# A change to a kernel

A Trainium2 kernel in raw Bass. Each change is traced through the code before it is run; then its result is given, and at the end why.

## The inputs

From the reference program:

~~~python
kernel_name = 'mk_sandwich_d1_jaxref_r8_345f2d'
~~~

The reference program's inputs, by name, type and shape:

~~~text
L0_attn_x: float32 [4, 256, 256]
L0_attn_norm_w: float32 [256]
L0_attn_in_proj_w: float32 [1024, 256]
L0_attn_conv_w: float32 [512, 1, 4]
L0_attn_conv_b: float32 [512]
L0_attn_x_proj_w: float32 [33, 512]
L0_attn_dt_w: float32 [512, 1]
L0_attn_dt_b: float32 [512]
L0_attn_A_log: float32 [512, 16]
L0_attn_D_param: float32 [512]
L0_attn_out_proj_w: float32 [256, 512]
L0_ffn_router_weight: float32 [32, 256]
L0_ffn_e_bias: float32 [32]
L0_ffn_Wg: float32 [32, 176, 256]
L0_ffn_Wu: float32 [32, 176, 256]
L0_ffn_Wd: float32 [32, 256, 176]
L0_ffn_sWg: float32 [352, 256]
L0_ffn_sWu: float32 [352, 256]
L0_ffn_sWd: float32 [256, 352]
~~~

## The kernel

This version passes the check below. Parts that the changes do not touch are left out, as marked.

~~~python
from contextlib import ExitStack
import concourse.bass as bass
import numpy as np
from concourse import mybir
ALU = mybir.AluOpType
ACT = mybir.ActivationFunctionType
AX = mybir.AxisListType
F32 = mybir.dt.float32
F32R = mybir.dt.float32r
BF16 = mybir.dt.bfloat16
P = 128
BATCH, SEQ, D = 4, 256, 256
TOK = BATCH * SEQ
NT = TOK // P
HALF = 512
NH = TOK // HALF
TPH = NT // NH
KD = D // P
DI = 512
NQ = DI // P
NS = 16
KC = 4
NX = 2 * NS + 1
EPS = 1e-5
E, I, SI = 32, 176, 352
NG, TKG, TOPK = 8, 4, 8
GE = E // NG
SCALE = 2.5
NBS = (SI + P - 1) // P
NBE = E * I // P
assert NBE * P == E * I
NB = NBS + NBE
WB = 2 * KD * P + D
RING = 3
assert NBS == RING
LEAD = NH * NBS
TAIL = NB % RING
assert TAIL == 2
CW = 3 * E
GATE_BANK, UP_BANK, CW_BANK = (4, 7), 5, 6
SUM_PLACE = [(0, 0), (0, D), (2, 0), (2, D), (4, 0), (5, 0), (6, 0), (7, 0)]
OFF_NW = 0
OFF_CONV = OFF_NW + KD
OFF_CB = OFF_CONV + NQ * KC
OFF_XP = OFF_CB + NQ
OFF_DTW = OFF_XP + NQ * NX
OFF_DTB = OFF_DTW + NQ
OFF_AL = OFF_DTB + NQ
OFF_DP = OFF_AL + NQ * NS
OFF_RW = OFF_DP + NQ
NPAR = OFF_RW + KD * E
def build(nc, x, w_in, params, w_out, e_bias, w_moe, ident_d, sel_row_d, sel_c_d, sel_cw_d, out):
    with ExitStack() as ctx:
        def sb(name, shape, dt=F32):
            return ctx.enter_context(nc.sbuf_tensor(name, shape, dt))
        def sem(name):
            return ctx.enter_context(nc.semaphore(name))
        x_sb = sb("x_sb", [P, NT, D])
        x1 = sb("x1", [P, NT, D])
        wout = sb("wout", [P, NQ, D])
        par = sb("par", [P, NPAR])
        idn = sb("idn", [P, P])
        eb = sb("eb", [P, E])
        stats = sb("stats", [P, NT, 6])
        mv = sb("mv", [P, NT, 2])
        sd = sb("sd", [P, NT])
        rstd = sb("rstd", [P, NT])
        ssq = sb("ssq", [P, NT])
        rms = sb("rms", [P, NT])
        rrms = sb("rrms", [P, NT])
        a_sb = sb("a_sb", [P, NQ * NS])
        xc = sb("xc", [P, NQ, TOK])
        sz = sb("sz", [P, NQ, TOK])
        ddiag = sb("ddiag", [P, NQ, P])
        selrow = sb("selrow", [NX, P])
        selc = sb("selc", [3 * 2 * NS, NS, P], BF16)
        with ExitStack() as early:
            def sbe(name, shape, dt=F32):
                return early.enter_context(nc.sbuf_tensor(name, shape, dt))
            junk = sbe("junk", [P, D])
            xn = sbe("xn", [P, NT, D])
            cacc = sbe("cacc", [P, 2, TOK])
            gap = 2 * NS // 4 * TOK - (D + NT * D + 2 * TOK)
            sbe("gap", [P, gap])
            xnh = sbe("xnh", [P, KD, TOK], F32R)
            xnl = sbe("xnl", [P, KD, TOK], F32R)
            winh = sbe("winh", [P, KD, 2 * DI], F32R)
            winl = sbe("winl", [P, KD, 2 * DI], F32R)
            win = sbe("win", [P, KD, 2 * DI])
        with ExitStack() as scanning:
            def sbs(name, shape, dt=F32):
                return scanning.enter_context(nc.sbuf_tensor(name, shape, dt))
            bbc = sbs("bbc", [P, NS, TOK])
            xs = sbs("xs", [NX, TOK])
            xdt = sbs("xdt", [P, TOK])
            c3 = sbs("c3", [3 * 2 * NS, TOK], BF16)
            sp_abs = sbs("sp_abs", [P, TOK])
            sp_exp = sbs("sp_exp", [P, TOK])
            sp_w = sbs("sp_w", [P, TOK])
            sp_relu = sbs("sp_relu", [P, TOK])
            dt = sbs("dt", [P, 2, TOK])
            dtu = sbs("dtu", [P, 2, TOK])
            dbu = sbs("dbu", [P, 4, TOK])
            with ExitStack() as splitting:
                cmid = splitting.enter_context(nc.sbuf_tensor("cmid", [2 * NS, TOK], BF16))
                cres = splitting.enter_context(nc.sbuf_tensor("cres", [2 * NS, 2, TOK], F32))
            hs = sbs("hs", [P, 4, TOK])
        xn2 = sb("xn2", [P, NT, D])
        x2 = sb("x2", [P, NT, D])
# ... lines 110 to 128 left out
        ps = ctx.enter_context(nc.psum_tensor("ps", [P, 8, HALF], F32))
        def pair(k):
            return ps[:, 2 * k:2 * k + 2, :].rearrange("p a b -> p (a b)")
        b_scratch = nc.dram_tensor("b_scratch", [NS, TOK], F32, kind="Internal").ap()
        s_x = [sem(f"x_loaded{g}") for g in range(NH)]
        s_par = sem("params_loaded")
        s_id = sem("ident_loaded")
        s_win = sem("w_in_loaded")
        s_wout = sem("w_out_loaded")
        s_sel = sem("selectors_loaded")
# ... lines 139 to 142 left out
        dve_step = sem("dve_step")
        s_var = sem("variance_ready")
        s_sd = sem("deviation_ready")
        s_x1 = sem("x1_ready")
# ... lines 147 to 152 left out
        s_xnl = sem("xn_low_ready")
        s_winh = sem("w_in_high_ready")
        s_winl = sem("w_in_low_ready")
        s_inp = sem("in_proj_done")
        s_tap = sem("first_tap_ready")
# ... lines 158 to 160 left out
        s_xp = sem("x_proj_done")
        s_xs = sem("xs_ready")
        s_dtb = sem("dt_row_broadcast")
        s_xdt = sem("xdt_ready")
        s_c3 = sem("c_parts_ready")
        s_a = sem("a_ready")
        s_ea = sem("exp_a_log_ready")
        s_zero = sem("first_columns_zeroed")
        act_sp = sem("softplus_step")
# ... lines 170 to 201 left out
        s_d = sem("down_done")
        s_sg = sem("silu_gate_ready")
        s_m1 = sem("gated_ready")
        s_h = sem("h_ready")
        s_hh = sem("h_high_ready")
        s_hl = sem("h_low_ready")
        s_wld = [sem(f"expert_weights_loaded{k}") for k in range(RING)]
        s_wh = sem("w_high_ready")
        s_wl = sem("w_low_ready")
        s_acc = sem("sums_copied")
        s_tp3 = sem("sums_transposed")
        s_var4 = sem("variance4_ready")
        s_sd4 = sem("deviation4_ready")
        s_fin = sem("final_ready")
        block = ctx.enter_context(nc.Block())
        @block.sync
        def _(sp):
            xt = x.rearrange("b s d -> (b s) d").rearrange("(t p) d -> p t d", p=P)
            for g in range(NH):
                sp.dma_start(x_sb[:, g * TPH:(g + 1) * TPH, :], xt[:, g * TPH:(g + 1) * TPH, :]).then_inc(s_x[g], 16)
            sp.dma_start(idn[:], ident_d).then_inc(s_id, 16)
            sp.dma_start(par[:], params).then_inc(s_par, 16)
            sp.dma_start(win[:], w_in).then_inc(s_win, 16)
            sp.dma_start(selrow[:], sel_row_d).then_inc(s_sel, 16)
            sp.dma_start(selc[:], sel_c_d).then_inc(s_sel, 16)
            sp.dma_start(wout[:], w_out).then_inc(s_wout, 16)
            sp.dma_start(eb[:], e_bias.rearrange("(a e) -> a e", a=1).to_broadcast([P, E])).then_inc(s_wout, 16)
            sp.wait_ge(s_xs, 1)
            sp.dma_start(b_scratch, xs[0:NS, :]).then_inc(s_bw, 16)
            sp.wait_ge(s_bw, 16)
            for k in range(4):
                if k:
                    sp.wait_ge(s_bbc, 16 * k)
                if k == 2:
                    sp.wait_ge(s_inp, 2 * NQ)
                src = b_scratch[4 * k:4 * k + 4, :].rearrange("(a n) t -> a n t", a=1).to_broadcast([P, 4, TOK])
                sp.dma_start(bbc[:, 4 * k:4 * k + 4, :], src).then_inc(s_bbc, 16)
            sp.wait_ge(s_yz, NQ)
            sp.dma_start(selcw[:], sel_cw_d).then_inc(s_selcw, 16)
            for b in range(RING):
                sp.dma_start(wraw[:, b, :], w_moe[b]).then_inc(s_wld[b], 16)
            with sp.Fori(1, NB // RING) as m:
                for s in range(RING):
                    sp.wait_ge(s_wl, RING * m + (s - RING + 1))
                    sp.dma_start(wraw[:, s, :], w_moe[bass.ds(RING * m + s, 1), :, :].rearrange("a p w -> p (a w)")).then_inc(s_wld[s], 16)
            for b in range(NB - TAIL, NB):
                sp.wait_ge(s_wl, b - RING + 1)
                sp.dma_start(wraw[:, b % RING, :], w_moe[b]).then_inc(s_wld[b % RING], 16)
            ot = out.rearrange("b s d -> (b s) d").rearrange("(t p) d -> p t d", p=P)
            for g in range(NH):
                sp.wait_ge(s_fin, TPH * (g + 1))
                sp.dma_start(ot[:, g * TPH:(g + 1) * TPH, :], xn2[:, g * TPH:(g + 1) * TPH, :]).then_inc(s_out, 16)
            sp.wait_ge(s_out, 16 * NH)
        @block.tensor
        def _(pe):
            pe.wait_ge(s_id, 16)
            for g in range(NH):
                for t in range(g * TPH, (g + 1) * TPH):
                    pe.wait_ge(s_xn, t + 1)
# ... lines 261 to 264 left out
            def in_proj(j):
                slot = (2, 3, 0)[j % 3]
                rows = slice(j * P, (j + 1) * P)
                for h in range(NH):
                    if j == 0:
                        pe.wait_ge(s_xnl, KD * (h + 1))
                    cols = slice(h * HALF, (h + 1) * HALF)
                    for k in range(KD):
                        for n, (w, r) in enumerate(((winh, xnh), (winh, xnl), (winl, xnh))):
                            mm = nc.tensor.matmul(ps[:, 2 * slot + h, :], w[:, k, rows], r[:, k, cols],
                                                  start=(k == 0 and n == 0), stop=(k == KD - 1 and n == 2))
                mm.then_inc(s_inp, 1)
            def x_proj(j):
                pe.wait_ge(s_xc, j + 1)
                for h in range(NH):
                    mm = nc.tensor.matmul(ps[0:NX, 2 + h, :], par[:, OFF_XP + j * NX:OFF_XP + (j + 1) * NX],
                                          xc[:, j, h * HALF:(h + 1) * HALF], start=(j == 0), stop=(j == NQ - 1))
                mm.then_inc(s_xp, 1)
            pe.wait_ge(s_winl, 1)
            pe.wait_ge(s_par, 16)
            for j in range(NQ):
                if j == 3:
                    pe.wait_ge(s_conv, 1)
                in_proj(j)
            for j in range(NQ):
                x_proj(j)
            pe.wait_ge(s_xs, 1)
            pe.wait_ge(s_sel, 32)
            for h in range(NH):
                mm = nc.tensor.matmul(ps[:, 2 + h, :], selrow[:], xs[:, h * HALF:(h + 1) * HALF], start=True, stop=True)
            mm.then_inc(s_dtb, 1)
            for j in range(3):
                pe.wait_ge(s_conv, j + 2)
                in_proj(NQ + j)
            def c_bcast(n, wait):
                pe.wait_ge(*wait)
                for h in range(NH):
                    lhs = selc[:, n, :] if not in_loop(n) else selc[:, bass.ds(n, 1), :].rearrange("p a b -> p (a b)")
                    mm = nc.tensor.matmul(ps[:, 4 + h, :], lhs, c3[:, h * HALF:(h + 1) * HALF], start=True, stop=True)
                mm.then_inc(s_cb, 1)
            def y_start(q):
                pe.wait_ge(s_dd, 1)
                if q > 0:
                    pe.wait_ge(s_yz, q)
                for h in range(NH):
                    nc.tensor.matmul(ps[:, 6 + h, :], ddiag[:, q, :], xc[:, q, h * HALF:(h + 1) * HALF],
                                     start=True, stop=False)
            def y_add(slot, wait, last):
                pe.wait_ge(*wait)
                for h in range(NH):
                    mm = nc.tensor.matmul(ps[:, 6 + h, :], idn[:], hs[:, slot, h * HALF:(h + 1) * HALF],
                                          start=False, stop=last)
                mm.then_inc(s_y, 1)
# ... lines 318 to 342 left out
            def transpose_xf(g):
                for t in range(g * TPH, (g + 1) * TPH):
                    pe.wait_ge(s_xf, t + 1)
                    for k in range(KD):
                        mm = nc.tensor.transpose(ps[:, 2 * k + g, (t % TPH) * P:(t % TPH + 1) * P],
                                                 xn2[:, t, k * P:(k + 1) * P], idn[:])
                mm.then_inc(s_tp2, 1)
            def logits():
                rw = par[:, OFF_RW:OFF_RW + KD * E].rearrange("p (k e) -> p k e", k=KD)
                pe.wait_ge(s_xl, KD * NH)
                for t in range(NT):
                    for k in range(KD):
                        for part in (xfh, xfl):
                            mm = nc.tensor.matmul(ps[:, CW_BANK, t * E:(t + 1) * E],
                                                  part[:, k, t * P:(t + 1) * P].bitcast(F32), rw[:, k, :],
                                                  start=(k == 0 and part is xfh), stop=(k == KD - 1 and part is xfl))
                mm.then_inc(s_lg, 1)
            def transpose_combine(h):
                pe.wait_ge(s_cmb, 1)
                if h:
                    pe.wait_ge(s_cwT, h)
                for t in range(h * TPH, (h + 1) * TPH):
                    mm = nc.tensor.transpose(ps[0:E, CW_BANK, (t % TPH) * P:(t % TPH + 1) * P],
                                             rt[:, 0, t * E:(t + 1) * E], idn[:])
                mm.then_inc(s_cT, 1)
            def three(dst, w_cols, rhs_h, rhs_l, slot, start, stop):
                for n, (w, r) in enumerate(((wh, rhs_h), (wh, rhs_l), (wl, rhs_h))):
                    mm = nc.tensor.matmul(dst, w[:, slot, w_cols], r, start=(start and n == 0), stop=(stop and n == 2),
                                          skip_group_check=True)
                return mm
            def gate_up(half, par2, slot, b, step, first):
                cols = slice(half * HALF, (half + 1) * HALF)
                pe.wait_ge(s_wl, b + 1)
                if not first:
                    pe.wait_ge(s_sg, step - 1)
                for k in range(KD):
                    mm = three(ps[:, GATE_BANK[par2], :], slice(k * P, (k + 1) * P), xfh[:, k, cols], xfl[:, k, cols],
                               slot, k == 0, k == KD - 1)
                mm.then_inc(s_g, 1)
                if not (first and step == 0):
                    pe.wait_ge(s_h, step)
                for k in range(KD):
                    mm = three(ps[:, UP_BANK, :], slice((KD + k) * P, (KD + k + 1) * P), xfh[:, k, cols],
                               xfl[:, k, cols], slot, k == 0, k == KD - 1)
                mm.then_inc(s_u, 1)
            def weigh(half, b):
                lhs = selcw[:, bass.ds(b - NBS, 1), :].rearrange("p a b -> p (a b)") if in_loop(b) else selcw[:, b - NBS, :]
                nc.tensor.matmul(ps[:, CW_BANK, :], lhs, cw3[:, half * HALF:(half + 1) * HALF],
                                 start=True, stop=True).then_inc(s_c, 1)
            def down(half, par2, slot, steps, first, last):
                pe.wait_ge(s_hl, steps)
                for dblk in range(KD):
                    mm = three(ps[:, 2 * dblk + half, :], slice(2 * KD * P + dblk * P, 2 * KD * P + (dblk + 1) * P),
                               hh[:, par2, :], hl[:, par2, :], slot, first, last)
                mm.then_inc(s_d, 1)
            transpose_xf(0)
            pe.wait_ge(s_xl, KD)
            for i in range(LEAD):
                if i == NBS:
                    pe.wait_ge(s_xl, KD * NH)
                gate_up(i // NBS, i % 2, i % NBS, i % NBS, i, i < 2)
                if i == 0:
# ... lines 405 to 415 left out
            with pe.Fori(1, NB // RING) as m:
                for s in range(RING):
                    for half in range(NH):
                        b, step = RING * m + s, 2 * RING * m + (2 * s + half)
                        gate_up(half, half, s, b, step, False)
# ... lines 421 to 423 left out
            def transpose_sums(h):
                pe.wait_ge(s_acc, KD * (h + 1))
                for t in range(h * TPH, (h + 1) * TPH):
                    bank, col = SUM_PLACE[t]
                    for k in range(KD):
                        mm = nc.tensor.transpose(ps[:, bank, col + k * P:col + (k + 1) * P],
                                                 xc[:, k, t * P:(t + 1) * P], idn[:])
                    mm.then_inc(s_tp3, 1)
            first_step = 2 * (NB - TAIL)
            for i in range(2 * TAIL):
                b = NB - TAIL + i % TAIL
                gate_up(i // TAIL, i % 2, b % RING, b, first_step + i, False)
                weigh(i // TAIL, b)
                if i == 0:
                    down(1, 1, (b - 1) % RING, first_step, False, False)
                else:
                    down((i - 1) // TAIL, (i - 1) % 2, (NB - TAIL + (i - 1) % TAIL) % RING, first_step + i, False,
                         (i - 1) % TAIL == TAIL - 1)
            transpose_sums(0)
            down(1, 1, (NB - 1) % RING, 2 * NB, False, True)
            transpose_sums(1)
        @block.scalar
        def _(act):
            act.wait_ge(s_par, 16)
            act.wait_ge(s_win, 16)
            nc.scalar.copy(winh[:], win[:]).then_inc(s_winh, 1)
            nc.scalar.activation(a_sb[:], par[:, OFF_AL:OFF_AL + NQ * NS], ACT.Exp).then_inc(s_ea, 1)
            for g in range(NH):
                ts = slice(g * TPH, (g + 1) * TPH)
                act.wait_ge(s_var, g + 1)
                nc.scalar.activation(sd[:, ts], mv[:, ts, 1], ACT.Sqrt).then_inc(s_sd, 1)
                for t in range(g * TPH, (g + 1) * TPH):
                    act.wait_ge(s_x1, t + 1)
                    if t:
                        act.wait_ge(s_ss, t)
                    nc.scalar.activation(junk[:], x1[:, t, :], ACT.Square, accum_out=ssq[:, t:t + 1]).then_inc(s_ss, 1)
                act.wait_ge(s_ms, g + 1)
                nc.scalar.activation(rms[:, ts], ssq[:, ts], ACT.Sqrt).then_inc(s_rms, 1)
            def first_tap(j):
                slot = (2, 3, 0)[j % 3]
                act.wait_ge(s_inp, j + 1)
                if j >= 2:
                    act.wait_ge(s_xc, j - 1)
                nc.scalar.activation(cacc[:, j % 2, :], pair(slot), ACT.Identity,
                                     scale=par[:, OFF_CONV + j * KC + KC - 1:OFF_CONV + j * KC + KC],
                                     bias=par[:, OFF_CB + j:OFF_CB + j + 1]).then_inc(s_tap, 1)
            def silu_xc(j):
                act.wait_ge(s_conv, j + 1)
                nc.scalar.activation(xc[:, j, :], cacc[:, j % 2, :], ACT.Silu).then_inc(s_xc, 1)
            def silu_z(j):
                act.wait_ge(s_inp, NQ + j + 1)
                nc.scalar.activation(sz[:, j, :], pair((2, 3, 0)[(NQ + j) % 3]), ACT.Silu).then_inc(s_z, 1)
            def softplus(q):
                sc, bi = par[:, OFF_DTW + q:OFF_DTW + q + 1], par[:, OFF_DTB + q:OFF_DTB + q + 1]
                n = 5 * q
                if q:
                    act.wait_ge(s_dt, q)
                row = xdt[:] if q else pair(1)
                nc.scalar.activation(sp_abs[:], row, ACT.Abs, scale=sc, bias=bi).then_inc(act_sp, 1)
                act.wait_ge(act_sp, n + 1)
                nc.scalar.activation(sp_exp[:], sp_abs[:], ACT.Exp, scale=-1.0).then_inc(act_sp, 1)
                nc.scalar.activation(sp_relu[:], row, ACT.Relu, scale=sc, bias=bi).then_inc(act_sp, 1)
                act.wait_ge(act_sp, n + 2)
                nc.scalar.activation(sp_w[:], sp_exp[:], ACT.Identity, bias=1.0).then_inc(act_sp, 1)
                act.wait_ge(act_sp, n + 4)
                nc.scalar.activation(sp_abs[:], sp_w[:], ACT.Ln).then_inc(act_sp, 1)
            first_tap(0)
            first_tap(1)
            silu_xc(0)
            first_tap(2)
            silu_xc(1)
            first_tap(3)
            silu_xc(2)
            silu_xc(3)
            act.wait_ge(s_xp, NQ)
            nc.scalar.copy(xs[:], ps[0:NX, 2:4, :].rearrange("p a b -> p (a b)")).then_inc(s_xs, 1)
            act.wait_ge(s_dtb, 1)
            softplus(0)
            nc.scalar.copy(xdt[:], pair(1)).then_inc(s_xdt, 1)
            for j in range(3):
                silu_z(j)
            def decay(q, n, slot, wait):
                act.wait_ge(*wait)
                dst = pair(slot).rearrange("p (b s) -> p b s", b=BATCH)[:, :, 1:SEQ]
                src = dt[:, q % 2, :].rearrange("p (b s) -> p b s", b=BATCH)[:, :, 1:SEQ]
                sc = a_sb[:, bass.ds(n + NS * q, 1)] if in_loop(n) else a_sb[:, NS * q + n:NS * q + n + 1]
                nc.scalar.activation(dst, src, ACT.Exp, scale=sc).then_inc(s_da, 1)
            act.wait_ge(s_zero, 1)
            act.wait_ge(s_a, 1)
            act.wait_ge(s_xdt, 1)
            for q in range(NQ):
                act.wait_ge(s_dt, q + 1)
                for k in range(4):
                    u = NS * q + k
                    decay(q, k, k % 2, (s_scan, u - 1) if u >= 2 else (s_zero, 1))
                    if k == 1 and q == 0:
                        silu_z(3)
# ... lines 521 to 525 left out
            def w_high(slot, wait_load, wait_down):
                act.wait_ge(s_wld[slot], wait_load)
                if wait_down is not None:
                    act.wait_ge(s_d, wait_down)
                nc.scalar.copy(wh[:, slot, :], wraw[:, slot, :]).then_inc(s_wh, 1)
            def deviation(g, s_v, s_dev):
                ts = slice(g * TPH, (g + 1) * TPH)
                act.wait_ge(s_v, g + 1)
                nc.scalar.activation(sd[:, ts], mv[:, ts, 1], ACT.Sqrt).then_inc(s_dev, 1)
            def x_high(g):
                act.wait_ge(s_tp2, g + 1)
                for k in range(KD):
                    nc.scalar.copy(xfh[:, k, g * HALF:(g + 1) * HALF], ps[:, 2 * k + g, :]).then_inc(s_xh, 1)
            deviation(0, s_var2, s_sd2)
            deviation(0, s_var3, s_sd3)
            w_high(0, 16, None)
            deviation(1, s_var2, s_sd2)
            def act_step(par2, step, first):
                act.wait_ge(s_g, step + 1)
                if not first:
                    act.wait_ge(s_h, step - 1)
                nc.scalar.activation(sg[:, par2, :], ps[:, GATE_BANK[par2], :], ACT.Silu).then_inc(s_sg, 1)
                act.wait_ge(s_h, step + 1)
                if not first:
                    act.wait_ge(s_d, step - 1)
                nc.scalar.copy(hh[:, par2, :], hbuf[:, par2, :]).then_inc(s_hh, 1)
            x_high(0)
            w_high(1, 16, None)
            deviation(1, s_var3, s_sd3)
            w_high(2, 16, None)
            for i in range(LEAD):
                if i == 1:
# ... lines 558 to 562 left out
                if i == LEAD - 2:
                    act.wait_ge(s_cT, 1)
                    nc.scalar.copy(cwT[:, 0:HALF], ps[0:E, CW_BANK, :]).then_inc(s_cwT, 1)
            act.wait_ge(s_cT, 2)
            nc.scalar.copy(cwT[:, HALF:TOK], ps[0:E, CW_BANK, :]).then_inc(s_cwT, 1)
            w_high(0, 32, 2 * RING - 3)
            with act.Fori(1, NB // RING) as m:
                for s in range(RING):
                    act_step(0, 2 * RING * m + 2 * s, False)
                    if s + 1 < RING:
                        w_high(s + 1, 16 * m + 16, 2 * RING * m + (2 * (s + 1) - 3))
                    else:
                        w_high(0, 16 * m + 32, 2 * RING * m + (2 * RING - 3))
                    act_step(1, 2 * RING * m + (2 * s + 1), False)
            w_high((NB - 1) % RING, 16 * ((NB - 1) // RING + 1), 2 * (NB - 1) - 3)
            for i in range(2 * TAIL):
                act_step(i % 2, 2 * (NB - TAIL) + i, False)
                if i == TAIL:
                    act.wait_ge(s_d, 2 * NB - TAIL)
                    for k in range(KD):
                        nc.scalar.copy(xc[:, k, 0:HALF], ps[:, 2 * k, :]).then_inc(s_acc, 1)
            deviation(0, s_var4, s_sd4)
            act.wait_ge(s_d, 2 * NB)
            for k in range(KD):
                nc.scalar.copy(xc[:, k, HALF:TOK], ps[:, 2 * k + 1, :]).then_inc(s_acc, 1)
            deviation(1, s_var4, s_sd4)
        @block.gpsimd
        def _(pool):
            pool.wait_ge(s_winh, 1)
            nc.gpsimd.tensor_tensor(winl[:], win[:], winh[:].bitcast(F32), ALU.subtract).then_inc(s_winl, 1)
            def make_dtu(q):
                pool.wait_ge(s_dt, q + 1)
                if q >= 2:
                    pool.wait_ge(s_dbu, NS * (q - 1))
                nc.gpsimd.tensor_tensor(dtu[:, q % 2, :], dt[:, q % 2, :], xc[:, q, :], ALU.mult).then_inc(s_dtu, 1)
            def dbu_unit(q, n, slot, wait):
                if wait is not None:
                    pool.wait_ge(*wait)
                src = bbc[:, bass.ds(n, 1), :].rearrange("p a b -> p (a b)") if in_loop(n) else bbc[:, n, :]
                nc.gpsimd.tensor_tensor(dbu[:, slot, :], dtu[:, q % 2, :], src, ALU.mult).then_inc(s_dbu, 1)
            for q in range(NQ):
                pool.wait_ge(s_dtu, q + 1)
                if q == 0:
                    pool.wait_ge(s_bbc, 16)
                for k in range(4):
                    u = NS * q + k
                    dbu_unit(q, k, k, (s_scan, u - 3) if u >= 4 else None)
                with pool.Fori(1, 4) as j:
                    if q == 0:
                        pool.wait_ge(s_bbc, 16 * j + 16)
                    for k in range(4):
                        dbu_unit(q, 4 * j + k, k, (s_scan, 4 * j + (NS * q + k - 3)))
                if q + 1 < NQ:
                    make_dtu(q + 1)
            ts = slice(TPH, NT)
            pool.wait_ge(s_n2, 1)
            nc.gpsimd.tensor_tensor(x2[:, ts, :], x_sb[:, ts, :], x1[:, ts, :], ALU.add).then_inc(s_x2, 1)
            for b in range(NBS):
                pool.wait_ge(s_wh, b + 1)
                nc.gpsimd.tensor_tensor(wl[:, b, :], wraw[:, b, :], wh[:, b, :].bitcast(F32),
                                        ALU.subtract).then_inc(s_wl, 1)
            def low(par2, step, first):
                pool.wait_ge(s_hh, step + 1)
                if not first:
                    pool.wait_ge(s_d, step - 1)
                nc.gpsimd.tensor_tensor(hl[:, par2, :], hbuf[:, par2, :], hh[:, par2, :].bitcast(F32),
                                        ALU.subtract).then_inc(s_hl, 1)
            for i in range(LEAD):
                low(i % 2, i, i < 2)
            with pool.Fori(1, NB // RING) as m:
                for i in range(2 * RING):
                    low(i % 2, 2 * RING * m + i, False)
            for i in range(2 * (NB - TAIL), 2 * NB):
                low(i % 2, i, False)
        @block.vector
        def _(dve):
            count = [0]
            def after(ins):
                count[0] += 1
                ins.then_inc(dve_step, 1)
                dve.wait_ge(dve_step, count[0])
            def moments(src, g, s_ready):
                for t in range(g * TPH, (g + 1) * TPH):
                    last = nc.vector.bn_stats(stats[:, t, :], src(t))
                after(last)
                for t in range(g * TPH, (g + 1) * TPH):
                    last = nc.vector.bn_aggr(mv[:, t, :], stats[:, t, :])
                after(last)
                ts = slice(g * TPH, (g + 1) * TPH)
                nc.vector.tensor_scalar(mv[:, ts, 1], mv[:, ts, 1], EPS, None, ALU.add).then_inc(s_ready, 1)
            def inverse(g, s_dev):
                ts = slice(g * TPH, (g + 1) * TPH)
                dve.wait_ge(s_dev, g + 1)
                after(nc.vector.reciprocal(rstd[:, ts], sd[:, ts]))
            def normed(dst, src, t):
                return nc.vector.tensor_scalar(dst, src, mv[:, t, 0:1], rstd[:, t:t + 1], ALU.subtract, ALU.mult)
            for g in range(NH):
                dve.wait_ge(s_x[g], 16)
                moments(lambda t: x_sb[:, t, :], g, s_var)
            dve.wait_ge(s_ea, 1)
            nc.vector.tensor_scalar(a_sb[:], a_sb[:], -1.0, None, ALU.mult).then_inc(s_a, 1)
            for g in range(NH):
                inverse(g, s_sd)
                for t in range(g * TPH, (g + 1) * TPH):
                    normed(x1[:, t, :], x_sb[:, t, :], t).then_inc(s_x1, 1)
                ts = slice(g * TPH, (g + 1) * TPH)
                dve.wait_ge(s_ss, TPH * (g + 1))
                nc.vector.tensor_scalar(ssq[:, ts], ssq[:, ts], 1.0 / D, EPS, ALU.mult, ALU.add).then_inc(s_ms, 1)
                dve.wait_ge(s_rms, g + 1)
                after(nc.vector.reciprocal(rrms[:, ts], rms[:, ts]))
                for t in range(g * TPH, (g + 1) * TPH):
                    nc.vector.tensor_scalar(xn[:, t, :], x1[:, t, :], rrms[:, t:t + 1], None, ALU.mult).then_inc(s_xn, 1)
            for g in range(NH):
                dve.wait_ge(s_tp, g + 1)
                for k in range(KD):
                    cols, nw = slice(g * HALF, (g + 1) * HALF), par[:, OFF_NW + k:OFF_NW + k + 1]
                    nc.vector.tensor_scalar(xnh[:, k, cols], ps[:, 2 * g + k, :], nw, None, ALU.mult).then_inc(s_xnh, 1)
                    dve.wait_ge(s_xnh, KD * g + k + 1)
                    nc.vector.scalar_tensor_tensor(out=xnl[:, k, cols], in0=ps[:, 2 * g + k, :], scalar=nw,
                                                   in1=xnh[:, k, cols].bitcast(F32), op0=ALU.mult,
                                                   op1=ALU.subtract).then_inc(s_xnl, 1)
            for q in range(NQ):
                last = nc.vector.tensor_scalar(ddiag[:, q, :], idn[:], par[:, OFF_DP + q:OFF_DP + q + 1], None, ALU.mult)
            last.then_inc(s_dd, 1)
            for j in range(NQ):
                slot = (2, 3, 0)[j % 3]
                xi = pair(slot).rearrange("p (b s) -> p b s", b=BATCH)
                acc = cacc[:, j % 2, :].rearrange("p (b s) -> p b s", b=BATCH)
                dve.wait_ge(s_tap, j + 1)
                for shift in range(1, KC):
                    w = par[:, OFF_CONV + j * KC + KC - 1 - shift:OFF_CONV + j * KC + KC - shift]
                    ins = nc.vector.scalar_tensor_tensor(out=acc[:, :, shift:SEQ], in0=xi[:, :, 0:SEQ - shift], scalar=w,
                                                         in1=acc[:, :, shift:SEQ], op0=ALU.mult, op1=ALU.add)
                    if shift < KC - 1:
                        after(ins)
                    else:
                        ins.then_inc(s_conv, 1)
            def three_parts(dst, rows, src, mid, res):
                after(nc.vector.tensor_copy(dst[0:rows, :], src))
                after(nc.vector.tensor_tensor(res[:, 0, :], src, dst[0:rows, :], ALU.subtract))
                after(nc.vector.tensor_copy(mid, res[:, 0, :]))
                after(nc.vector.tensor_tensor(res[:, 1, :], res[:, 0, :], mid, ALU.subtract))
                nc.vector.tensor_copy(dst[rows:2 * rows, :], mid)
                return nc.vector.tensor_copy(dst[2 * rows:3 * rows, :], res[:, 1, :])
            dve.wait_ge(s_xs, 1)
            three_parts(c3, 2 * NS, xs[0:2 * NS, :], cmid[:], cres).then_inc(s_c3, 1)
            def make_dt(q):
                dve.wait_ge(act_sp, 5 * q + 5)
                nc.vector.scalar_tensor_tensor(out=sp_w[:], in0=sp_w[:], scalar=1.0, in1=sp_exp[:],
                                               op0=ALU.subtract, op1=ALU.subtract).then_inc(s_cor, 1)
                after(nc.vector.tensor_tensor(sp_relu[:], sp_relu[:], sp_abs[:], ALU.add))
                dve.wait_ge(s_cor, q + 1)
                if q >= 2:
                    dve.wait_ge(s_da, NS * (q - 1))
                    dve.wait_ge(s_dtu, q - 1)
                nc.vector.tensor_tensor(dt[:, q % 2, :], sp_relu[:], sp_w[:], ALU.subtract).then_inc(s_dt, 1)
            def scan(slot2, slot4, u, wait_y):
                dve.wait_ge(s_da, u + 1)
                dve.wait_ge(s_dbu, u + 1)
                if wait_y:
                    dve.wait_ge(s_y, u - 3)
                nc.vector.tensor_tensor_scan(hs[:, slot4, :], pair(slot2), dbu[:, slot4, :], 0.0,
                                             ALU.mult, ALU.add).then_inc(s_scan, 1)
            def times_c(slot4, u1):
                dve.wait_ge(s_scan, u1)
                dve.wait_ge(s_cb, u1)
                nc.vector.tensor_tensor(hs[:, slot4, :], hs[:, slot4, :], pair(2), ALU.mult).then_inc(s_hc, 1)
            def gate_y(q):
                dve.wait_ge(s_y, NS * (q + 1))
                nc.vector.tensor_tensor(sz[:, q, :], pair(3), sz[:, q, :], ALU.mult).then_inc(s_yz, 1)
            make_dt(0)
            dve.wait_ge(s_dt, 1)
            nc.vector.tensor_tensor(dtu[:, 0, :], dt[:, 0, :], xc[:, 0, :], ALU.mult).then_inc(s_dtu, 1)
            dve.wait_ge(s_z, 2)
            dve.wait_ge(s_xdt, 1)
# ... lines 738 to 755 left out
            def resid(t):
                dve.wait_ge(s_o, t + 1)
                return nc.vector.tensor_tensor(x1[:, t, :], ps[:, t, 0:D], x1[:, t, :], ALU.add)
            def sum_moments(g):
                for t in range(g * TPH, (g + 1) * TPH):
                    last = resid(t)
                after(last)
                moments(lambda t: x1[:, t, :], g, s_var2)
            def norm_sum(g):
                inverse(g, s_sd2)
                for t in range(g * TPH, (g + 1) * TPH):
                    last = normed(x1[:, t, :], x1[:, t, :], t)
                return last
            def norm_x2(g):
                inverse(g, s_sd3)
                for t in range(g * TPH, (g + 1) * TPH):
                    normed(xn2[:, t, :], x2[:, t, :], t).then_inc(s_xf, 1)
            sum_moments(0)
            after(norm_sum(0))
            for t in range(TPH):
                last = nc.vector.tensor_tensor(x2[:, t, :], x_sb[:, t, :], x1[:, t, :], ALU.add)
            after(last)
            moments(lambda t: x2[:, t, :], 0, s_var3)
            sum_moments(1)
            norm_x2(0)
            norm_sum(1).then_inc(s_n2, 1)
            dve.wait_ge(s_x2, 1)
            moments(lambda t: x2[:, t, :], 1, s_var3)
            norm_x2(1)
            def x_low(g):
                for k in range(KD):
                    cols = slice(g * HALF, (g + 1) * HALF)
                    dve.wait_ge(s_xh, KD * g + k + 1)
                    nc.vector.tensor_tensor(xfl[:, k, cols], ps[:, 2 * k + g, :], xfh[:, k, cols].bitcast(F32),
                                            ALU.subtract).then_inc(s_xl, 1)
            def w_low(slot, wait_high):
                dve.wait_ge(s_wh, wait_high)
                nc.vector.tensor_tensor(wl[:, slot, :], wraw[:, slot, :], wh[:, slot, :].bitcast(F32),
                                        ALU.subtract).then_inc(s_wl, 1)
            def shared_step(par2, step):
                dve.wait_ge(s_sg, step + 1)
                dve.wait_ge(s_u, step + 1)
                if step >= 2:
                    dve.wait_ge(s_hl, step - 1)
                nc.vector.tensor_tensor(hbuf[:, par2, :], ps[:, UP_BANK, :], sg[:, par2, :], ALU.mult).then_inc(s_h, 1)
            x_low(0)
            shared_step(0, 0)
            x_low(1)
            shared_step(1, 1)
            def r3(a):
                return a.rearrange("p (t e) -> p t e", t=NT)
            def r4(a):
                return a.rearrange("p (t g e) -> p t g e", t=NT, g=NG)
# ... lines 809 to 813 left out
            W = NT * NG
            def v(slot, part):
                return rt[:, slot, part * W:(part + 1) * W].rearrange("p (t g) -> p t g", t=NT)
# ... lines 817 to 834 left out
            shared_step(1, 3)
            after(nc.vector.tensor_scalar(v(2, 0), v(3, 1), float(TKG), None, ALU.is_lt))
            gm = rt[:, 2, 0:W].rearrange("p (t g e) -> p t g e", t=NT, e=1).to_broadcast([P, NT, NG, GE])
            after(nc.vector.tensor_tensor(r4(rt[:, 4, :]), r4(sfc), gm, ALU.mult))
            after(nc.vector.tensor_scalar(rt[:, 4, :], rt[:, 4, :], 0.0, None, ALU.add))
            for t in range(NT):
                last = nc.vector.max(rt[:, 5, t * TOPK:(t + 1) * TOPK], rt[:, 4, t * E:(t + 1) * E])
# ... lines 842 to 846 left out
            after(last)
            after(nc.vector.tensor_scalar(rt[:, 7, :], rt[:, 6, :], -3.0e38, None, ALU.is_equal))
            after(nc.vector.tensor_tensor(rt[:, 7, :], rt[:, 7, :], scores, ALU.mult))
            after(nc.vector.tensor_reduce(rt[:, 5, 0:NT], r3(rt[:, 7, :]), AX.X, ALU.add))
            after(nc.vector.tensor_scalar(rt[:, 5, 0:NT], rt[:, 5, 0:NT], 1e-20, None, ALU.add))
            after(nc.vector.reciprocal(rt[:, 5, NT:2 * NT], rt[:, 5, 0:NT]))
            inv = rt[:, 5, NT:2 * NT].rearrange("p (t e) -> p t e", e=1).to_broadcast([P, NT, E])
            after(nc.vector.tensor_tensor(r3(rt[:, 7, :]), r3(rt[:, 7, :]), inv, ALU.mult))
            nc.vector.tensor_scalar(rt[:, 0, :], rt[:, 7, :], SCALE, None, ALU.mult).then_inc(s_cmb, 1)
            shared_step(0, 4)
            shared_step(1, 5)
# ... lines 858 to 860 left out
            def routed_step(par2, step):
                dve.wait_ge(s_sg, step + 1)
                dve.wait_ge(s_u, step + 1)
                dve.wait_ge(s_h, step - 1)
                nc.vector.tensor_tensor(m1[:, par2, :], ps[:, UP_BANK, :], sg[:, par2, :], ALU.mult).then_inc(s_m1, 1)
                dve.wait_ge(s_m1, step + (1 - LEAD))
                dve.wait_ge(s_c, step + (1 - LEAD))
                dve.wait_ge(s_hl, step - 1)
                nc.vector.tensor_tensor(hbuf[:, par2, :], ps[:, CW_BANK, :], m1[:, par2, :], ALU.mult).then_inc(s_h, 1)
            with dve.Fori(1, NB // RING) as m:
                for s in range(RING):
# ... lines 872 to 877 left out
            def sums(t):
                bank, col = SUM_PLACE[t]
                return ps[:, bank, col:col + D]
            for g in range(NH):
                dve.wait_ge(s_tp3, TPH * (g + 1))
                moments(sums, g, s_var4)
                inverse(g, s_sd4)
                for t in range(g * TPH, (g + 1) * TPH):
# ... lines 886 to 889 left out
def in_loop(n):
    return not isinstance(n, int)
def kernel(**inputs):
# ... lines 893 to 895 left out
    def a(name):
        return np.asarray(inputs["L0_" + name])
    def rows(m, n):
        return m.reshape(n, P, -1).transpose(1, 0, 2)
    params = np.concatenate([
        rows(a("attn_norm_w"), KD).reshape(P, -1),
        rows(a("attn_conv_w").reshape(DI, KC), NQ).reshape(P, -1),
        rows(a("attn_conv_b"), NQ).reshape(P, -1),
        rows(a("attn_x_proj_w").T, NQ).reshape(P, -1),
        rows(a("attn_dt_w"), NQ).reshape(P, -1),
        rows(a("attn_dt_b"), NQ).reshape(P, -1),
        rows(a("attn_A_log"), NQ).reshape(P, -1),
        rows(a("attn_D_param"), NQ).reshape(P, -1),
        rows(a("ffn_router_weight").T, KD).reshape(P, -1),
    ], axis=1)
    pad = np.zeros((NB * P - E * I - SI, D), np.float32)
    def blocks(routed, shared):
        return np.concatenate([shared, pad, routed]).reshape(NB, P, D)
    def stationary(w):
        return w.reshape(NB, P, KD, P).transpose(0, 3, 2, 1).reshape(NB, P, KD * P)
# ... lines 916 to 927 left out
    arrays = {
        "x": a("attn_x"),
        "w_in": rows(a("attn_in_proj_w").T, KD),
        "params": params,
        "w_out": rows(a("attn_out_proj_w").T, NQ),
        "e_bias": a("ffn_e_bias"),
        "w_moe": np.concatenate([gate, up, down], axis=2),
# ... lines 935 to 941 left out
    aps = [nc.dram_tensor(n, v.shape, mybir.dt.from_np(v.dtype), kind="ExternalInput").ap() for n, v in arrays.items()]
    aps.append(nc.dram_tensor("out", (BATCH, SEQ, D), F32, kind="ExternalOutput").ap())
# ... lines 944 to 946 left out
~~~

## The check

Each version is built for the chip and then run in the instruction-level simulator with its race detector on. The run must end, and the outputs must be finite and agree with the reference within bounds. A version can fail by a data race, a semaphore race, a deadlock, NaN or inf, wrong values, a read of memory that it has not written, or a refusal by the build. The simulator fills memory that was never written with NaN and refuses most reads of bytes that still belong to an earlier tile. The race detector takes semaphore waits and drains, with what follows from them, as order. Queue order serves between TensorE's matmuls and transposes, except in the row-tile case below; on another engine it does not order a compute instruction's write after an earlier compute instruction's read, whatever the distance. It also counts as data races, when nothing orders them, two engines on one PSUM bank and 32-partition quadrant, reads included; two matmuls from different row tiles of one tiling mode into one bank and quadrant; and two Pool instructions in which different Q7 cores both read or both write the same 16 partitions, the cores being counted from each operand's start partition. A wait on an engine's compute instruction covers its earlier compute instructions. Most reads of SBUF or PSUM bytes last written under another tensor's name are refused, padding included.

## Change 1, to the kernel above

~~~diff
--- before.py
+++ after.py
@@ -219,9 +219,9 @@
             xt = x.rearrange("b s d -> (b s) d").rearrange("(t p) d -> p t d", p=P)
             for g in range(NH):
                 sp.dma_start(x_sb[:, g * TPH:(g + 1) * TPH, :], xt[:, g * TPH:(g + 1) * TPH, :]).then_inc(s_x[g], 16)
+            sp.dma_start(win[:], w_in).then_inc(s_win, 16)
             sp.dma_start(idn[:], ident_d).then_inc(s_id, 16)
             sp.dma_start(par[:], params).then_inc(s_par, 16)
-            sp.dma_start(win[:], w_in).then_inc(s_win, 16)
             sp.dma_start(selrow[:], sel_row_d).then_inc(s_sel, 16)
             sp.dma_start(selc[:], sel_c_d).then_inc(s_sel, 16)
             sp.dma_start(wout[:], w_out).then_inc(s_wout, 16)
@@ -293,6 +293,7 @@
             for h in range(NH):
                 mm = nc.tensor.matmul(ps[:, 2 + h, :], selrow[:], xs[:, h * HALF:(h + 1) * HALF], start=True, stop=True)
             mm.then_inc(s_dtb, 1)
+            pe.wait_ge(s_winl, 2)
             for j in range(3):
                 pe.wait_ge(s_conv, j + 2)
                 in_proj(NQ + j)
@@ -444,10 +445,6 @@
             transpose_sums(1)
         @block.scalar
         def _(act):
-            act.wait_ge(s_par, 16)
-            act.wait_ge(s_win, 16)
-            nc.scalar.copy(winh[:], win[:]).then_inc(s_winh, 1)
-            nc.scalar.activation(a_sb[:], par[:, OFF_AL:OFF_AL + NQ * NS], ACT.Exp).then_inc(s_ea, 1)
             for g in range(NH):
                 ts = slice(g * TPH, (g + 1) * TPH)
                 act.wait_ge(s_var, g + 1)
@@ -459,6 +456,9 @@
                     nc.scalar.activation(junk[:], x1[:, t, :], ACT.Square, accum_out=ssq[:, t:t + 1]).then_inc(s_ss, 1)
                 act.wait_ge(s_ms, g + 1)
                 nc.scalar.activation(rms[:, ts], ssq[:, ts], ACT.Sqrt).then_inc(s_rms, 1)
+                act.wait_ge(s_win, 16)
+                nc.scalar.copy(winh[:, :, g * DI:(g + 1) * DI], win[:, :, g * DI:(g + 1) * DI]).then_inc(s_winh, 1)
+            act.wait_ge(s_par, 16)
             def first_tap(j):
                 slot = (2, 3, 0)[j % 3]
                 act.wait_ge(s_inp, j + 1)
@@ -497,6 +497,7 @@
             silu_xc(3)
             act.wait_ge(s_xp, NQ)
             nc.scalar.copy(xs[:], ps[0:NX, 2:4, :].rearrange("p a b -> p (a b)")).then_inc(s_xs, 1)
+            nc.scalar.activation(a_sb[:], par[:, OFF_AL:OFF_AL + NQ * NS], ACT.Exp).then_inc(s_ea, 1)
             act.wait_ge(s_dtb, 1)
             softplus(0)
             nc.scalar.copy(xdt[:], pair(1)).then_inc(s_xdt, 1)
@@ -588,8 +589,11 @@
             deviation(1, s_var4, s_sd4)
         @block.gpsimd
         def _(pool):
-            pool.wait_ge(s_winh, 1)
-            nc.gpsimd.tensor_tensor(winl[:], win[:], winh[:].bitcast(F32), ALU.subtract).then_inc(s_winl, 1)
+            for g in range(2):
+                rows = slice(g * DI, (g + 1) * DI)
+                pool.wait_ge(s_winh, g + 1)
+                nc.gpsimd.tensor_tensor(winl[:, :, rows], win[:, :, rows], winh[:, :, rows].bitcast(F32),
+                                        ALU.subtract).then_inc(s_winl, 1)
             def make_dtu(q):
                 pool.wait_ge(s_dt, q + 1)
                 if q >= 2:
@@ -656,15 +660,11 @@
                 after(nc.vector.reciprocal(rstd[:, ts], sd[:, ts]))
             def normed(dst, src, t):
                 return nc.vector.tensor_scalar(dst, src, mv[:, t, 0:1], rstd[:, t:t + 1], ALU.subtract, ALU.mult)
-            for g in range(NH):
-                dve.wait_ge(s_x[g], 16)
-                moments(lambda t: x_sb[:, t, :], g, s_var)
-            dve.wait_ge(s_ea, 1)
-            nc.vector.tensor_scalar(a_sb[:], a_sb[:], -1.0, None, ALU.mult).then_inc(s_a, 1)
-            for g in range(NH):
+            def layernorm_x(g):
                 inverse(g, s_sd)
                 for t in range(g * TPH, (g + 1) * TPH):
                     normed(x1[:, t, :], x_sb[:, t, :], t).then_inc(s_x1, 1)
+            def rms_norm(g):
                 ts = slice(g * TPH, (g + 1) * TPH)
                 dve.wait_ge(s_ss, TPH * (g + 1))
                 nc.vector.tensor_scalar(ssq[:, ts], ssq[:, ts], 1.0 / D, EPS, ALU.mult, ALU.add).then_inc(s_ms, 1)
@@ -672,7 +672,8 @@
                 after(nc.vector.reciprocal(rrms[:, ts], rms[:, ts]))
                 for t in range(g * TPH, (g + 1) * TPH):
                     nc.vector.tensor_scalar(xn[:, t, :], x1[:, t, :], rrms[:, t:t + 1], None, ALU.mult).then_inc(s_xn, 1)
-            for g in range(NH):
+            def xn_parts(g):
+                dve.wait_ge(s_par, 16)
                 dve.wait_ge(s_tp, g + 1)
                 for k in range(KD):
                     cols, nw = slice(g * HALF, (g + 1) * HALF), par[:, OFF_NW + k:OFF_NW + k + 1]
@@ -681,6 +682,16 @@
                     nc.vector.scalar_tensor_tensor(out=xnl[:, k, cols], in0=ps[:, 2 * g + k, :], scalar=nw,
                                                    in1=xnh[:, k, cols].bitcast(F32), op0=ALU.mult,
                                                    op1=ALU.subtract).then_inc(s_xnl, 1)
+            dve.wait_ge(s_x[0], 16)
+            moments(lambda t: x_sb[:, t, :], 0, s_var)
+            layernorm_x(0)
+            dve.wait_ge(s_x[1], 16)
+            moments(lambda t: x_sb[:, t, :], 1, s_var)
+            rms_norm(0)
+            layernorm_x(1)
+            xn_parts(0)
+            rms_norm(1)
+            xn_parts(1)
             for q in range(NQ):
                 last = nc.vector.tensor_scalar(ddiag[:, q, :], idn[:], par[:, OFF_DP + q:OFF_DP + q + 1], None, ALU.mult)
             last.then_inc(s_dd, 1)
@@ -704,7 +715,8 @@
                 after(nc.vector.tensor_tensor(res[:, 1, :], res[:, 0, :], mid, ALU.subtract))
                 nc.vector.tensor_copy(dst[rows:2 * rows, :], mid)
                 return nc.vector.tensor_copy(dst[2 * rows:3 * rows, :], res[:, 1, :])
-            dve.wait_ge(s_xs, 1)
+            dve.wait_ge(s_ea, 1)
+            nc.vector.tensor_scalar(a_sb[:], a_sb[:], -1.0, None, ALU.mult).then_inc(s_a, 1)
             three_parts(c3, 2 * NS, xs[0:2 * NS, :], cmid[:], cres).then_inc(s_c3, 1)
             def make_dt(q):
                 dve.wait_ge(act_sp, 5 * q + 5)
~~~

### Trace

1. Hunks in order.
- SP: the `win` load moves ahead of `idn` and `par`; semaphores s_win, s_id, s_par.
- PE: adds `pe.wait_ge(s_winl, 2)` after the s_dtb matmuls and before `in_proj(NQ + j)`.
- ACT start: removes the waits on s_par and s_win, the whole `winh` copy and the a_sb Exp.
- ACT norm loop: adds per g a wait on s_win and a copy of half g of `winh` (columns g*512 to g*512+511 of both k), then one wait on s_par after the loop.
- ACT later: Exp into a_sb, increment of s_ea, right after the `xs` copy.
- Pool: two half subtractions into `winl`, on s_winh 1 and 2, giving s_winl 1 and 2.
- DVE: the opening is split into layernorm_x, rms_norm and xn_parts, interleaved over g; xn_parts gains a wait on s_par; the a_sb negation moves.
- DVE: `dve.wait_ge(s_xs, 1)` before three_parts becomes `dve.wait_ge(s_ea, 1)` plus the negation.

2. SP order. Each of the three loads keeps its own semaphore, and each destination is read behind that semaphore. s_win reaches 16 only from the one `win` DMA. Queue position gives no completion order on DMA by the Trainium skill's DMA page, and no consumer relies on it.

3. Does the new DVE/ACT interleaving deadlock?
- DVE: s_x[0], moments 0 gives s_var 1. ACT writes sd[0:4], s_sd 1. DVE layernorm_x(0) gives s_x1 1 to 4; ACT squares t=0..3, s_ss 4, then waits for s_ms 1.
- DVE moments 1 needs only s_x[1] and gives s_var 2. rms_norm(0) sees s_ss 4, gives s_ms 1; ACT gives s_rms 1, then waits for s_win (DMA only), copies half 0, s_winh 1.
- ACT g=1: s_var 2 is there, s_sd 2. DVE layernorm_x(1) proceeds, s_x1 8. DVE xn_parts(0) waits s_tp 1, which PE gives from s_xn 4. ACT reaches s_ss 8; rms_norm(1) gives s_ms 2; s_rms 2, s_winh 2. xn_parts(1) waits s_tp 2 from s_xn 8.
No cycle; every value is reached by an increment already enabled.

4. Same-engine hazards on DVE. moments(1) writes stats and mv for t=4..7, while layernorm_x(0) reads mv and rstd for t=0..3: disjoint. rms_norm(0) rewrites ssq[0:4] after s_ss 4; ACT's g=1 squares write ssq[4:8]. rstd and rrms reads follow `after(...)`. mv[:, t, 0:1] comes from bn_aggr, which `after(last)` closes. These hold.

5. xn_parts(0) reads banks 0 and 1. The transpose destination is in the lines left out, but the DVE reads `ps[:, 2 * g + k, :]`, so g=1 lives in banks 2 and 3. in_proj(0) writes banks 4 and 5 and needs s_xnl 2, then 4; in_proj(2) reuses banks 0 and 1 after s_xnl 4, which covers both xn_parts. The banks stay apart.

6. Who now covers `par` and `idn` for DVE? The removed s_ea wait used to carry s_par. xn_parts has `dve.wait_ge(s_par, 16)`, ahead of ddiag and the taps. idn in ddiag is covered through s_tp, since PE waited for s_id before its transposes. ACT's first par read is first_tap, after `act.wait_ge(s_par, 16)`. The Exp comes later still.

7. Does three_parts still see xs? ACT issues the `xs` copy, then the Exp with s_ea. A wait on an engine's compute instruction covers its earlier compute instructions, so `dve.wait_ge(s_ea, 1)` covers xs. The negation waits on the Exp; decay waits for s_a. Closed.

8. Weight halves. in_proj(j) for j=0..3 uses rows 0 to 511, which are half 0, behind s_winl 1 (which carries s_winh 1). j=4..6 use rows 512 to 895 behind s_winl 2; a later j=7 on PE is behind it too. The concurrent writes of half 1 touch elements 512-1023 and 1536-2047, disjoint from the half 0 reads. Pool operands are SBUF only, and both instructions start at partition 0, so the Q7 cores keep the same partitions.

9. Who reuses the memory of `win`? The early tensors are freed and the scanning ones start at the same base. In fp32 words per partition: junk 256, xn 2048, cacc 2048, gap = 8*1024 - 4352 = 3840, total 8192. Then xnh 8192-10239, xnl 10240-12287, winh 12288-14335, winl 14336-16383, win 16384-18431. Scanning: bbc is 16*1024 = words 0-16383; xs 16384-17407 (partitions 0-32); xdt 17408-18431. So xs lies on win k=0, and xdt on win k=1. c3 starts after win.

10. What orders the last reads of win before the write of xs? ACT writes it after `act.wait_ge(s_xp, NQ)`. Formerly Pool read all of win before its only s_winl increment; PE waited for it before in_proj and x_proj, so s_xp carried Pool's completion. Now Pool's g=1 instruction reads win columns 512-1023 of both k, words 16896-17407 and 17920-18431. The first range is xs columns 512-1023.

11. Is there another path from that Pool read to ACT? Before the xs write Pool signals it only by s_winl 2. The one printed wait for 2 is on PE after the s_dtb matmuls, and those follow `pe.wait_ge(s_xs, 1)`, so it is later than the xs write. Before x_proj PE has only `pe.wait_ge(s_winl, 1)`. DVE waits on nothing from Pool before s_conv. Pool's g=1 is issued after s_winh 2, which bounds its start, not its end. ACT's own g=1 read of win is covered through s_tap, s_conv, s_xc and s_xp; Pool's is not. Nothing orders Pool's read against ACT's xs write.

12. Between the xs copy and the xdt copy ACT's only wait on another engine is `act.wait_ge(s_dtb, 1)`, whose increment also precedes PE's s_winl 2 wait. The same Pool read covers xdt columns 512-1023, so that is a second unordered pair. bbc over winh and winl waits `s_inp` 8, after s_winl 2, and is ordered.

13. Weighing. In time Pool's half subtraction probably ends well before x_proj does, so values would likely be right; but the detector goes by waits, and none exists. The access pair is missing its order on every schedule. No deadlock, build or stale-name fault was found. The forecast is a data race between Pool's second read of `win` and ACT's write of `xs`.

Verdict before the run: it fails with a data race (chance of passing: 5 in 100).

### Result

The version failed with a data race.

~~~text
RaceCondition: Single-core race (core 0)
WRITE(xs) without proper synchronization with prior op READ(win) which is Pool instruction #7, but this WRITE is only synchronized with Pool instructions through #6.
Prior Instruction I-1684 :  PL TensorTensor wait:S[w_in_high_ready]>=2 out=[dt.float32r@winl_set+512:[[2048, 128], [1024, 2], [1, 512]]] in=[dt.float32@win_set+512:[[2048, 128], [1024, 2], [1, 512]], dt.float32@winh_set+512:[[2048, 128], [1024, 2], [1, 512]]] op=AluOpType.subtract  update:S[w_in_low_ready]++1
Current Instruction I-1251 : ACT TensorCopy wait:S[x_proj_done]>=4 out=[dt.float32@xs_set:[[1024, 33], [1, 1024]]] in=[dt.float32@ps_set+1024:[[4096, 33], [1, 1024]]]  update:S[xs_ready]++1
~~~

## Trying a fix

Steps 10 and 11 found it: Pool instruction #7, waiting for `w_in_high_ready` 2, reads `win` from +512, while ACT's `xs` write waits only for `x_proj_done` 4 and is synchronized through Pool #6. Waiting for `s_winl` 2 on ACT before that write also orders step 12's `xdt` write.

~~~diff
--- before.py
+++ after.py
@@ -497,4 +497,5 @@
             silu_xc(3)
             act.wait_ge(s_xp, NQ)
+            act.wait_ge(s_winl, 2)
             nc.scalar.copy(xs[:], ps[0:NX, 2:4, :].rearrange("p a b -> p (a b)")).then_inc(s_xs, 1)
             nc.scalar.activation(a_sb[:], par[:, OFF_AL:OFF_AL + NQ * NS], ACT.Exp).then_inc(s_ea, 1)
~~~

Only Pool's second half subtraction brings `s_winl` to 2, so its read of `win` ends before ACT writes `xs` and, later in the same queue, `xdt`. That subtraction needs only `s_winh` 2, which ACT gives in the norm loop, so no cycle arises. The counts stay as they are, and the half-split copies, the reordered norms and the in_proj waits remain. A second fault hidden by the first, perhaps in left-out lines, is the remaining risk. Chance of passing: 91 in 100.

The patched version passed the check.

The pass confirms that ACT's wait for `s_winl` 2 closes the reported race, and the detector reports nothing for `xdt` either; the patched version was not run on a chip. It cures the fault and keeps the halves. It gives up the overlap of Pool's second subtraction with the `xs` copy. `pe.wait_ge(s_winl, 2)` now adds no order after `s_xs`; moved ahead of the `x_proj` loop instead, it would be another mend, through `s_xp`.

## Why change 1 failed

The rule, from the check's race detector: a write over bytes that another engine reads needs an order behind that read's completion, under whatever tensor names the two lie. Before the change one increment covered Pool's read of the whole of `win`, and PE waited for it ahead of the projections.

The missing order exists on the chip too. The Trainium skill's architecture overview calls unsynced concurrent access to one memory a real hazard. A late Pool read would put wrong low parts in `winl`; the time gap probably hides this.

The trace in hindsight. Steps 9 to 11 decided it and hold: the overlay of `xs` on `win`, and the absence of any wait on `s_winl` 2 before the copy. Step 12's second pair, the `xdt` copy over `win` k = 1 at words 17920 to 18431, is real by the same waits but was not reported; in the patched version ACT's wait stands ahead of both copies. The pass also bears out steps 3 to 8 on the reordered norms and halves, as far as the check goes. Steps 3 and 5 lean on left-out transpose lines for `s_tp` and the banks. Step 13's remark on timing is a guess.

To carry over. When one instruction with one increment is split into parts with counted increments, take every buffer it reads and find what later reuses those bytes; each overwriter must be ordered behind the count of the last part that touches them, not the first.
